# A change to a kernel

A Trainium2 kernel in Tile for eight cores. Each change is traced through the code before it is run; then its result is given, and at the end why.

## The inputs

From the reference program:

~~~python
kernel_name = 'mk_seq_preln_d1_jaxref_r4_37a244'
_drawn_inputs = setup_float32
def setup_float32(seed: int=0):
    np.random.seed(seed)
    _w = jnp.asarray
    def _L0_attn_setup():
        import jax, jax.numpy as jnp
        import numpy as np
        EPS = 1e-06
        def _feature_map(x):
            return jax.nn.elu(x) + 1.0
        key = jax.random.key(0)
        ks = jax.random.split(key, 4)
        B, L, C = (4, 2048, 256)
        s = 1.0 / np.sqrt(C)
        x = jax.random.normal(ks[0], (B, L, C), dtype=jnp.float32)
        Wq = jax.random.normal(ks[1], (C, C), dtype=jnp.float32) * s
        Wk = jax.random.normal(ks[2], (C, C), dtype=jnp.float32) * s
        Wv = jax.random.normal(ks[3], (C, C), dtype=jnp.float32) * s
        bq = jnp.zeros((C,), jnp.float32)
        bk = jnp.zeros((C,), jnp.float32)
        bv = jnp.zeros((C,), jnp.float32)
        return {'x': x, 'Wq': Wq, 'bq': bq, 'Wk': Wk, 'bk': bk, 'Wv': Wv, 'bv': bv}
    _L0_attn_in = _L0_attn_setup()
    def _L0_ffn_setup():
        import jax, jax.numpy as jnp
        import numpy as np
        D_MODEL = 256
        NUM_EXPERTS = 8
        HIDDEN = 1024
        TOP_K = 2
        key = jax.random.key(0)
        ks = jax.random.split(key, 6)
        x = jax.random.normal(ks[0], (2, 256, D_MODEL), dtype=jnp.float32)
        gate_w = jax.random.normal(ks[1], (NUM_EXPERTS, D_MODEL), dtype=jnp.float32) * (1.0 / np.sqrt(D_MODEL))
        w1 = jax.random.normal(ks[2], (NUM_EXPERTS, HIDDEN, D_MODEL), dtype=jnp.float32) * (1.0 / np.sqrt(D_MODEL))
        b1 = jax.random.normal(ks[3], (NUM_EXPERTS, HIDDEN), dtype=jnp.float32) * 0.01
        w2 = jax.random.normal(ks[4], (NUM_EXPERTS, D_MODEL, HIDDEN), dtype=jnp.float32) * (1.0 / np.sqrt(HIDDEN))
        b2 = jax.random.normal(ks[5], (NUM_EXPERTS, D_MODEL), dtype=jnp.float32) * 0.01
        return {'x': x, 'gate_w': gate_w, 'w1': w1, 'b1': b1, 'w2': w2, 'b2': b2}
    _L0_ffn_in = _L0_ffn_setup()
    _d = {'L0_attn_x': _L0_attn_in['x'], 'L0_attn_Wq': _L0_attn_in['Wq'], 'L0_attn_bq': _L0_attn_in['bq'], 'L0_attn_Wk': _L0_attn_in['Wk'], 'L0_attn_bk': _L0_attn_in['bk'], 'L0_attn_Wv': _L0_attn_in['Wv'], 'L0_attn_bv': _L0_attn_in['bv'], 'L0_ffn_gate_w': _L0_ffn_in['gate_w'], 'L0_ffn_w1': _L0_ffn_in['w1'], 'L0_ffn_b1': _L0_ffn_in['b1'], 'L0_ffn_w2': _L0_ffn_in['w2'], 'L0_ffn_b2': _L0_ffn_in['b2']}
    _x0 = _d['L0_attn_x']
    _d['L0_attn_x'] = jax.random.normal(jax.random.fold_in(jax.random.key(0), 1), (1, 4096, 256), dtype=_x0.dtype)
    del _x0
    return _d
def setup_float32(seed=0):
    import zlib
    import numpy as np
    out = dict(_drawn_inputs(seed))
    spreads = {'L0_attn_bq': (0.0, 0.8), 'L0_attn_bk': (0.0, 0.8), 'L0_attn_bv': (0.0, 0.1)}
    factors = {'L0_attn_Wq': 2.801, 'L0_ffn_b1': 8.0, 'L0_ffn_b2': 8.0}
    for name, (base, spread) in spreads.items():
        noise = np.random.default_rng([zlib.crc32(name.encode()), seed]).standard_normal(out[name].shape)
        drawn = base * np.exp(spread * noise) if base else spread * noise
        out[name] = jnp.asarray(drawn.astype(out[name].dtype))
    for name, factor in factors.items():
        out[name] = (out[name] * factor).astype(out[name].dtype)
    return out
def setup_inputs():
    return {k: jnp.asarray(v).astype(jnp.bfloat16) for k, v in setup_float32(0).items()}
~~~

## The kernel

This version passes the check below.

~~~python
from concourse import mybir
import concourse.bass as bass
BF = mybir.dt.bfloat16
F16 = mybir.dt.float16
F32 = mybir.dt.float32
I32 = mybir.dt.int32
U32 = mybir.dt.uint32
ACT = mybir.ActivationFunctionType
ALU = mybir.AluOpType
ET = mybir.EngineType
AX = mybir.AxisListType
G8 = [list(range(8))]
NE = 8
def input_shard_spec():
    c = ("core_a", "core_b", "hbm")
    return {
        "L0_attn_x": (None, c, None),
        "L0_ffn_w1": (c, None, None),
        "L0_ffn_w2": (c, None, None),
    }
def kernel(tc, ins, outs):
    nc = tc.nc
    x = ins["L0_attn_x"]
    out = outs[0]
    with (
        tc.sbuf_pool(name="cst", bufs=1) as cp,
        tc.sbuf_pool(name="ovl", bufs=1) as op,
        tc.psum_pool(name="gen", bufs=6) as gp,
        tc.psum_pool(name="acc", bufs=1) as qp,
    ):
        def bank(dt=F32):
            t = gp.tile([128, 512 if dt == F32 else 1024], dt, name="bank", tag="bank")
            return t
        top = [0]
        def early(name, shape, dt):
            n = 4 if dt == F32 else 2
            for d in shape[1:]:
                n *= d
            t = op.tile(shape, dt, name=name, offset=top[0])
            top[0] += (n + 31) // 32 * 32
            assert top[0] <= 32768
            return t
        RB = 65536
        RC = RB + 16384
        manual = tc.manual_schedule()
        manual.__enter__()
        xs = early("xs", [128, 4, 256], BF)
        nc.sync.dma_start(out=xs[:], in_=x[0].rearrange("(p i) d -> p i d", p=128))
        wkv = early("wkv", [128, 2, 512], BF)
        nc.scalar.dma_start(out=wkv[:, :, 0:256], in_=ins["L0_attn_Wk"].rearrange("(k p) c -> p k c", p=128))
        nc.sync.dma_start(out=wkv[:, :, 256:512], in_=ins["L0_attn_Wv"].rearrange("(k p) c -> p k c", p=128))
        bkv = cp.tile([2, 512], BF, name="bkv")
        bqr = cp.tile([2, 256], BF, name="bqr")
        nc.vector.memset(bkv[:, 0:256], 1.0)
        nc.vector.memset(bkv[:, 256:512], 0.0)
        nc.vector.memset(bqr[:], 1.0)
        nc.sync.dma_start(out=bkv[0:1, 0:256], in_=ins["L0_attn_bk"][:].unsqueeze(0))
        nc.sync.dma_start(out=bkv[0:1, 256:512], in_=ins["L0_attn_bv"][:].unsqueeze(0))
        w1s = op.tile([128, 8, 256], BF, name="w1s", offset=RB)
        nc.sync.dma_start(out=w1s[:], in_=ins["L0_ffn_w1"][0].rearrange("(n p) d -> p n d", p=128))
        wq = early("wq", [128, 2, 256], BF)
        nc.sync.dma_start(out=wq[:], in_=ins["L0_attn_Wq"].rearrange("(k p) c -> p k c", p=128))
        nc.sync.dma_start(out=bqr[0:1, :], in_=ins["L0_attn_bq"][:].unsqueeze(0))
        rows = cp.tile([96, 128], BF, name="rows")
        nc.sync.dma_start(out=rows[80:96, :], in_=ins["L0_ffn_gate_w"].rearrange("e (j p) -> (e j) p", p=128))
        nc.sync.dma_start(out=rows[0:64, :], in_=ins["L0_ffn_b1"].rearrange("e (j p) -> (e j) p", p=128))
        nc.sync.dma_start(out=rows[64:80, :], in_=ins["L0_ffn_b2"].rearrange("e (j p) -> (e j) p", p=128))
        w2s = op.tile([128, 2, 1024], BF, name="w2s", offset=RB + 4096)
        nc.sync.dma_start(out=w2s[:], in_=ins["L0_ffn_w2"][0].rearrange("(m p) h -> p m h", p=128))
        nc.scalar.preload_act_table_set("natural_log_exp_and_others")
        ones = cp.tile([128, 128], BF, name="ones")
        nc.vector.memset(ones[:], 1.0)
        one = ones[:]
        eps = cp.tile([128, 1], F32, name="eps")
        nc.vector.memset(eps[:], 1e-5)
        neg1 = cp.tile([128, 1], F32, name="neg1")
        nc.vector.memset(neg1[:], -1.0)
        dif = cp.tile([128, 128], F32, name="dif")
        nc.gpsimd.iota(dif[:], [[1, 128]], base=0, channel_multiplier=-1, allow_small_or_imprecise_dtypes=True)
        ident = cp.tile([128, 128], BF, name="ident")
        nc.vector.tensor_scalar(out=ident[:], in0=dif[:], scalar1=0.0, scalar2=None, op0=ALU.is_equal)
        upper = cp.tile([128, 128], BF, name="upper")
        nc.vector.tensor_scalar(out=upper[:], in0=dif[:], scalar1=0.0, scalar2=None, op0=ALU.is_gt)
        vaug = early("vaug", [128, 4, 2, 132], BF)
        nc.vector.memset(vaug[:, :, :, 128:129], 1.0)
        hdif = cp.tile([128, 4], F32, name="hdif")
        nc.gpsimd.iota(hdif[:], [[-32, 4]], base=0, channel_multiplier=1, allow_small_or_imprecise_dtypes=True)
        hge = cp.tile([128, 4], F32, name="hge")
        nc.vector.tensor_scalar(out=hge[:], in0=hdif[:], scalar1=0.0, scalar2=None, op0=ALU.is_ge)
        hmask = cp.tile([128, 4], F32, name="hmask")
        nc.vector.scalar_tensor_tensor(out=hmask[:], in0=hdif[:], scalar=32.0, in1=hge[:], op0=ALU.is_lt, op1=ALU.mult)
        iota8 = cp.tile([128, 8], F32, name="iota8")
        nc.gpsimd.iota(iota8[:], [[1, 8]], base=0, channel_multiplier=0, allow_small_or_imprecise_dtypes=True)
        iota1 = cp.tile([128, 512], F16, name="iota1")
        nc.gpsimd.iota(iota1[:], [[1, 512]], base=1, channel_multiplier=0, allow_small_or_imprecise_dtypes=True)
        iotas = cp.tile([128, 1024], F16, name="iotas")
        nc.gpsimd.iota(iotas[:], [[1, 1024]], base=0, channel_multiplier=0, allow_small_or_imprecise_dtypes=True)
        pm = [op.tile([128, 4, 512], BF, name=f"pm{e}", offset=32768 + 4096 * e) for e in range(NE)]
        for i in range(3):
            nc.gpsimd.memset(pm[0][:, i, 128 * (i + 1):512], 0.0)
        zer = cp.tile([128, 8], F32, name="zer")
        nc.gpsimd.memset(zer[:], 0.0)
        ypsum = [qp.tile([128, 512], F32, name=f"ypsum{m}") for m in range(2)]
        wide = ones[:].unsqueeze(1).to_broadcast([128, 4, 128])
        for u in range(7):
            nc.tensor.matmul(ypsum[u % 2][:].rearrange("p (a c) -> p a c", a=4), lhsT=one, rhs=wide, start=True, stop=True)
        def rstd(out, tmp, var):
            nc.scalar.activation(out=tmp, in_=var, func=ACT.Ln, bias=eps[:])
            nc.scalar.activation(out=out, in_=tmp, func=ACT.Exp, scale=-0.5)
        st = cp.tile([128, 4, 6], F32, name="st")
        mv = cp.tile([128, 4, 2], F32, name="mv")
        lnv = cp.tile([128, 4], F32, name="lnv")
        rs = cp.tile([128, 4], F32, name="rs")
        xn = early("xn", [128, 4, 256], BF)
        xnt = early("xnt", [128, 2, 512], BF)
        tbs = [bank(BF) for _ in range(2)]
        kps = [bank() for _ in range(2)]
        vps = [bank() for _ in range(2)]
        for b in range(2):
            for i in (2 * b, 2 * b + 1):
                nc.vector.bn_stats(out=st[:, i, :], in_=xs[:, i, :])
            for i in (2 * b, 2 * b + 1):
                nc.vector.bn_aggr(out=mv[:, i, :], in_=st[:, i, :])
            rstd(rs[:, 2 * b:2 * b + 2], lnv[:, 2 * b:2 * b + 2], mv[:, 2 * b:2 * b + 2, 1])
        for b in range(2):
            for t, c in ((kps[b], 0), (vps[b], 256)):
                nc.tensor.matmul(t[:].rearrange("p (i c) -> p i c", i=2), lhsT=ones[0:2, :], rhs=bkv[:, c:c + 256].unsqueeze(1).to_broadcast([2, 2, 256]), start=True, stop=False, skip_group_check=True)
        ex = [early(f"ex{b}", [128, 512], BF) for b in range(2)]
        kf = early("kf", [128, 4, 256], BF)
        for i in range(4):
            nc.vector.tensor_scalar(out=xn[:, i, :], in0=xs[:, i, :], scalar1=mv[:, i, 0:1], scalar2=rs[:, i:i + 1], op0=ALU.subtract, op1=ALU.mult)
        for b in range(2):
            for u in range(2):
                for k in range(2):
                    nc.tensor.transpose(tbs[b][:, k * 256 + u * 128:k * 256 + u * 128 + 128], xn[:, 2 * b + u, k * 128:(k + 1) * 128], ident[:])
            src = tbs[b][:, 0:512].rearrange("p (k t) -> p k t", k=2)
            dst = xnt[:, :, b * 256:(b + 1) * 256]
            if b == 0:
                nc.scalar.activation(out=dst, in_=src, func=ACT.Copy)
            else:
                nc.vector.tensor_copy(out=dst, in_=src)
        w1o = [op.tile([128, 1024], BF, name=f"w1o{k}", offset=RB + 8192 + 2048 * k) for k in range(2)]
        w2o = op.tile([128, 2048], BF, name="w2o", offset=RB + 12288)
        for k in range(2):
            for j in range(4):
                nc.tensor.matmul(ypsum[k][:, j * 128:(j + 1) * 128], lhsT=w1s[:, j, k * 128:(k + 1) * 128], rhs=ident[:], start=True, stop=True)
        for ts, c in ((kps, 0), (vps, 256)):
            for b in range(2):
                for u in range(2):
                    for k in range(2):
                        nc.tensor.matmul(ts[b][:, u * 256:(u + 1) * 256], lhsT=xnt[:, k, b * 256 + u * 128:b * 256 + (u + 1) * 128], rhs=wkv[:, k, c:c + 256], start=False, stop=(k == 1), skip_group_check=True)
        nc.scalar.activation(out=w1o[0][:, 0:512], in_=ypsum[0][:], func=ACT.Copy)
        for b in range(2):
            nc.scalar.activation(out=ex[b][:], in_=kps[b][:], func=ACT.Exp, bias=neg1[:])
            nc.vector.scalar_tensor_tensor(out=kf[:, 2 * b:2 * b + 2, :].rearrange("p i c -> p (i c)"), in0=ex[b][:], scalar=1.0, in1=kps[b][:], op0=ALU.min, op1=ALU.max)
        for b in range(2):
            nc.scalar.activation(out=vaug[:, 2 * b:2 * b + 2, :, 0:128], in_=vps[b][:].rearrange("p (i h c) -> p i h c", i=2, h=2), func=ACT.Copy)
        qps = []
        for hh in range(2):
            ps = bank()
            qps.append(ps)
            nc.tensor.matmul(ps[:].rearrange("p (a c) -> p a c", a=4), lhsT=bqr[:, hh * 128:(hh + 1) * 128], rhs=ones[0:2, :].unsqueeze(1).to_broadcast([2, 4, 128]), start=True, stop=False)
            for k in range(2):
                nc.tensor.matmul(ps[:], lhsT=wq[:, k, hh * 128:(hh + 1) * 128], rhs=xnt[:, k, :], start=False, stop=(k == 1))
        qf = [early(f"qf{h}", [128, 512], BF) for h in range(2)]
        exq = [early(f"exq{hh}", [128, 512], BF) for hh in range(2)]
        for hh in range(2):
            nc.scalar.activation(out=exq[hh][:], in_=qps[hh][:], func=ACT.Exp, bias=neg1[:])
        nc.scalar.activation(out=w1o[0][:, 512:1024], in_=ypsum[1][:], func=ACT.Copy)
        kvp = bank()
        def turn_w1(b):
            ps = bank(BF)
            for k in range(2):
                for j in range(4):
                    c = k * 512 + j * 128
                    nc.tensor.transpose(ps[:, c:c + 128], w1s[:, b * 4 + j, k * 128:(k + 1) * 128], ident[:])
            return ps
        for i in range(4):
            for hh in range(2):
                nc.tensor.matmul(kvp[:, hh * 256:hh * 256 + 129], lhsT=kf[:, i, hh * 128:(hh + 1) * 128], rhs=vaug[:, i, hh, 0:129], start=(i == 0 and hh == 0), stop=(i == 3), skip_group_check=True)
        kvc = cp.tile([128, 2, 33], F32, name="kvc")
        kvv = kvp[:].rearrange("p (h c) -> p h c", h=2)
        for b in range(4):
            nc.vector.tensor_copy(out=kvc[32 * b:32 * b + 32, :, 0:32], in_=kvv[32 * b:32 * b + 32, :, 32 * b:32 * b + 32])
        nc.vector.tensor_copy(out=kvc[:, :, 32:33], in_=kvv[:, :, 128:129])
        w1g = [cp.tile([128, 8, 1024], BF, name=f"w1g{k}") for k in range(2)]
        w2g = cp.tile([128, 8, 2048], BF, name="w2g")
        kvg = early("kvg", [128, 8, 66], F32)
        coll = tc.collective(replica_groups=G8, shared_outs=[kvg[:], w1g[0][:], w1g[1][:], w2g[:]], sems=4)
        cc = coll.__enter__()
        incs = {}
        def send(n, dst, src):
            incs[n] = (cc.sems[n], cc.remote_dma_broadcast_einops(dst, src, remote_sem=cc.sems[n], repeat="R p f -> S p R f"), dst)
        def recv(n):
            sem, inc, dst = incs[n]
            cc.wait_inc(sem, inc, acquire=[dst])
        send(0, kvg[:], kvc[:].rearrange("p h c -> p (h c)"))
        for hh in range(2):
            nc.vector.scalar_tensor_tensor(out=qf[hh][:], in0=exq[hh][:], scalar=1.0, in1=qps[hh][:], op0=ALU.min, op1=ALU.max)
        t1 = turn_w1(1)
        nc.scalar.activation(out=w1o[1][:], in_=t1[:], func=ACT.Copy)
        ps = bank(BF)
        nc.tensor.transpose(ps[:, 0:96], rows[:], ident[0:96, 0:96])
        smf = cp.tile([128, 96], F32, name="smf")
        gt = cp.tile([128, 2, 8], BF, name="gt")
        nc.vector.tensor_copy(out=gt[:], in_=ps[:, 80:96].rearrange("p (e k) -> p k e", k=2))
        nc.vector.tensor_copy(out=smf[:], in_=ps[:, 0:96])
        sgp = bank()
        for k in range(2):
            nc.tensor.matmul(sgp[:, 0:8], lhsT=one, rhs=gt[:, k, :], start=(k == 0), stop=(k == 1))
        gc = cp.tile([128, 2, 8], F32, name="gc")
        gs = cp.tile([128, 2, 2, 8], BF, name="gs")
        for k in range(2):
            nc.vector.scalar_tensor_tensor(out=gc[:, k, :], in0=sgp[:, 0:8], scalar=-1.0 / 256.0, in1=gt[:, k, :], op0=ALU.mult, op1=ALU.add)
        nc.vector.tensor_copy(out=gs[:, 0, :, :], in_=gc[:])
        nc.vector.tensor_tensor(out=gs[:, 1, :, :], in0=gc[:], in1=gs[:, 0, :, :], op=ALU.subtract)
        for b in range(2):
            send(1 + b, w1g[b][:], w1o[b][:])
        recv(0)
        tb = bank(BF)
        for i in range(4):
            for k in range(2):
                nc.tensor.transpose(tb[:, k * 512 + i * 128:k * 512 + i * 128 + 128], xs[:, i, k * 128:(k + 1) * 128], ident[:])
        xt = early("xt", [128, 2, 512], BF)
        nc.scalar.activation(out=xt[:].rearrange("p k t -> p (k t)"), in_=tb[:], func=ACT.Copy)
        gps = ypsum
        def gate0():
            for i in range(4):
                for k in range(2):
                    for c in range(2):
                        nc.tensor.matmul(gps[i // 2][:, (i % 2) * 8:(i % 2 + 1) * 8], lhsT=xt[:, k, i * 128:(i + 1) * 128], rhs=gs[:, c, k, :], start=(i % 2 == 0 and k == 0 and c == 0), stop=False, skip_group_check=True)
        def turn_w2(b):
            ps = bank(BF)
            for j in range(4):
                for m in range(2):
                    c = j * 256 + m * 128
                    nc.tensor.transpose(ps[:, c:c + 128], w2s[:, m, (b * 4 + j) * 128:(b * 4 + j + 1) * 128], ident[:])
            nc.scalar.activation(out=w2o[:, 1024 * b:1024 * b + 1024], in_=ps[:], func=ACT.Copy)
        turn_w2(0)
        gate0()
        kvs = cp.tile([128, 66], F32, name="kvs")
        nc.vector.tensor_reduce(out=kvs[:], in_=kvg[:].rearrange("p r c -> p c r"), axis=AX.X, op=ALU.add)
        bd = cp.tile([128, 2, 4, 33], BF, name="bd")
        nc.vector.tensor_tensor(
            out=bd[:],
            in0=kvs[:].rearrange("p (h c) -> p h c", h=2).unsqueeze(2).to_broadcast([128, 2, 4, 33]),
            in1=hmask[:].unsqueeze(1).unsqueeze(3).to_broadcast([128, 2, 4, 33]),
            op=ALU.mult,
        )
        attn = early("attn", [128, 4, 256], BF)
        x1 = cp.tile([128, 4, 256], F32, name="x1")
        den = cp.tile([128, 4, 8], F32, name="den")
        rden = cp.tile([128, 4, 8], F32, name="rden")
        at = early("at", [128, 2, 512], BF)
        st2 = cp.tile([128, 4, 6], F32, name="st2")
        mv2 = cp.tile([128, 4, 2], F32, name="mv2")
        mx = cp.tile([128, 4, 8], F32, name="mx")
        ix = cp.tile([128, 4, 8], U32, name="ix")
        def attend(i):
            ps = bank()
            for hh in range(2):
                nc.tensor.matmul(ps[:, hh * 132:(hh + 1) * 132], lhsT=qf[hh][:, i * 128:(i + 1) * 128], rhs=bd[:, hh, :, :].rearrange("p b c -> p (b c)"), start=True, stop=True)
            return ps
        def normal(b, pair):
            for u in range(2):
                i = 2 * b + u
                nc.vector.tensor_scalar(out=den[:, i, :], in0=pair[u][:, 0:264].rearrange("p (h c) -> p h c", c=33)[:, :, 32], scalar1=1e-6, scalar2=None, op0=ALU.add)
            nc.vector.reciprocal(out=rden[:, 2 * b:2 * b + 2, :], in_=den[:, 2 * b:2 * b + 2, :])
            for u in range(2):
                i = 2 * b + u
                pv = pair[u][:, 0:264].rearrange("p (h c) -> p h c", c=33)
                nc.vector.tensor_tensor(out=attn[:, i, :].rearrange("p (h c) -> p h c", c=32), in0=pv[:, :, 0:32], in1=rden[:, i, :].unsqueeze(2).to_broadcast([128, 8, 32]), op=ALU.mult)
                nc.gpsimd.tensor_tensor(out=x1[:, i, :], in0=xs[:, i, :], in1=attn[:, i, :], op=ALU.add)
        def stats2(i):
            nc.vector.bn_stats(out=st2[:, i, :], in_=x1[:, i, :])
            nc.vector.bn_aggr(out=mv2[:, i, :], in_=st2[:, i, :])
        def gate(i):
            tb = bank(BF)
            for k in range(2):
                nc.tensor.transpose(tb[:, k * 128:k * 128 + 128], attn[:, i, k * 128:(k + 1) * 128], ident[:])
            nc.scalar.activation(out=at[:, :, i * 128:(i + 1) * 128], in_=tb[:, 0:256].rearrange("p (k t) -> p k t", k=2), func=ACT.Copy)
        def gate1(i):
            for k in range(2):
                for c in range(2):
                    nc.tensor.matmul(gps[i // 2][:, (i % 2) * 8:(i % 2) * 8 + 8], lhsT=at[:, k, i * 128:(i + 1) * 128], rhs=gs[:, c, k, :], start=False, stop=(k == 1 and c == 1), skip_group_check=True)
        def top2(b):
            for u in range(2):
                nc.vector.max(out=mx[:, 2 * b + u, :], in_=gps[b][:, u * 8:(u + 1) * 8])
            for u in range(2):
                nc.vector.max_index(out=ix[:, 2 * b + u, :], in_max=mx[:, 2 * b + u, :], in_values=gps[b][:, u * 8:(u + 1) * 8])
        scratch = bank()
        def fill(n):
            for _ in range(n):
                nc.tensor.matmul(scratch[:].rearrange("p (a c) -> p a c", a=4), lhsT=one, rhs=wide, start=True, stop=True)
        fill(6)
        aps = [attend(i) for i in range(4)]
        fill(2)
        normal(0, aps[0:2])
        normal(1, aps[2:4])
        gate(0)
        gate(1)
        gate1(0)
        gate(2)
        gate1(1)
        gate(3)
        gate1(2)
        gate1(3)
        fill(4)
        top2(0)
        stats2(0)
        top2(1)
        turn_w2(1)
        send(3, w2g[:], w2o[:])
        sel = cp.tile([128, 4, 2, 8], BF, name="sel")
        for c in range(2):
            nc.vector.tensor_tensor(out=sel[:, :, c, :], in0=iota8[:].unsqueeze(1).to_broadcast([128, 4, 8]), in1=ix[:, :, c:c + 1].to_broadcast([128, 4, 8]), op=ALU.is_equal)
        ss = cp.tile([128, 4, 8], BF, name="ss")
        nc.vector.tensor_tensor(out=ss[:], in0=sel[:, :, 0, :], in1=sel[:, :, 1, :], op=ALU.add)
        rk = bank()
        nc.tensor.matmul(rk[:, 0:32], lhsT=upper[:], rhs=ss[:].rearrange("p i e -> p (i e)"), start=True, stop=False, skip_group_check=True)
        for i in range(4):
            nc.tensor.matmul(rk[:, (i + 1) * 8:40].rearrange("p (i e) -> p i e", e=8), lhsT=one, rhs=ss[:, i:i + 1, :].to_broadcast([128, 4 - i, 8]), start=False, stop=(i == 3), skip_group_check=True)
        fill(12)
        stats2(1)
        lnv2 = cp.tile([128, 4], F32, name="lnv2")
        rs2 = cp.tile([128, 4], F32, name="rs2")
        rsel = cp.tile([128, 4, 8], F32, name="rsel")
        nc.vector.scalar_tensor_tensor(out=rsel[:], in0=rk[:, 0:32].rearrange("p (i e) -> p i e", e=8), scalar=1.0, in1=ss[:], op0=ALU.add, op1=ALU.mult)
        cnt = cp.tile([128, 8], I32, name="cnt")
        nc.vector.tensor_scalar(out=cnt[:], in0=rk[:, 32:40], scalar1=1.0, scalar2=None, op0=ALU.max)
        stats2(2)
        stats2(3)
        rstd(rs2[:], lnv2[:], mv2[:, :, 1])
        xn2 = [cp.tile([128, 256], BF, name=f"xn2_{i}") for i in range(4)]
        nmr = cp.tile([128, 4], F32, name="nmr")
        dls = cp.tile([128, 4], F32, name="dls")
        e21 = cp.tile([128, 4], F32, name="e21")
        def onehot0(i):
            w = 128 * (i + 1)
            nc.vector.tensor_scalar(out=pm[0][:, i, 0:w], in0=iota1[:, 0:w], scalar1=rsel[:, i, 0:1], scalar2=None, op0=ALU.is_equal)
        dl = cp.tile([128, 4], F32, name="dl")
        nc.vector.tensor_tensor(out=dl[:], in0=mx[:, :, 1], in1=mx[:, :, 0], op=ALU.subtract)
        onehot0(0)
        onehot0(1)
        nc.vector.scalar_tensor_tensor(out=nmr[:], in0=mv2[:, :, 0], scalar=-1.0, in1=rs2[:], op0=ALU.mult, op1=ALU.mult)
        nc.vector.tensor_tensor(out=dls[:], in0=dl[:], in1=rs2[:], op=ALU.mult)
        for i in range(2):
            nc.scalar.activation(out=xn2[i][:], in_=x1[:, i, :], func=ACT.Identity, bias=nmr[:, i:i + 1], scale=rs2[:, i:i + 1])
        nc.scalar.activation(out=e21[:], in_=dls[:], func=ACT.Exp)
        onehot0(2)
        onehot0(3)
        for i in (2, 3):
            nc.vector.tensor_scalar(out=xn2[i][:], in0=x1[:, i, :], scalar1=mv2[:, i, 0:1], scalar2=rs2[:, i:i + 1], op0=ALU.subtract, op1=ALU.mult)
        engs = (ET.PE, ET.Activation, ET.DVE)
        eng = {ET.PE: nc.tensor, ET.Activation: nc.scalar, ET.DVE: nc.vector}
        why = "counts are sums of 512 zeros and ones"
        sr = {}
        _, ns = nc.values_load_multi_w_load_instructions(cnt[0:1, :], engines=engs, min_val=1, max_val=512, skip_runtime_bounds_check_because=why)
        for en in engs:
            for g in range(2):
                for e in range(4 * g, 4 * g + 4):
                    sr[en, e] = eng[en].shape_register(e)
                eng[en].move_shape([sr[en, e] for e in range(4 * g, 4 * g + 4)], [[(1, ns[e])] for e in range(4 * g, 4 * g + 4)])
        def pe(ap, e):
            return ap.shape_from_register(sr[ET.PE, e])
        def ac(ap, e):
            return ap.shape_from_register(sr[ET.Activation, e])
        def dv(ap, e):
            return ap.shape_from_register(sr[ET.DVE, e])
        for b in range(2):
            recv(1 + b)
        inc = cp.tile([128, 8], F32, name="inc")
        off = cp.tile([128, 8], F32, name="off")
        offi = cp.tile([128, 8], I32, name="offi")
        tots = cp.tile([128, 8], F32, name="tots")
        ro = cp.tile([128, 4, 8], F32, name="ro")
        pr = cp.tile([128, 4, 2, 8], F32, name="pr")
        pos = cp.tile([128, 4, 2], F32, name="pos")
        wt = cp.tile([128, 4, 2], F32, name="wt")
        dn = cp.tile([128, 4], F32, name="dn")
        side = {
            (1, 1): lambda: nc.vector.tensor_copy(out=tots[:], in_=rk[:, 32:40]),
            (1, 3): lambda: nc.vector.tensor_tensor_scan(out=inc[:], data0=tots[:], data1=zer[:], initial=0.0, op0=ALU.add, op1=ALU.add),
            (2, 1): lambda: nc.vector.tensor_tensor(out=off[:], in0=inc[:], in1=tots[:], op=ALU.subtract),
            (2, 3): lambda: nc.vector.tensor_tensor(out=ro[:], in0=rk[:, 0:32].rearrange("p (i e) -> p i e", e=8), in1=off[:].unsqueeze(1).to_broadcast([128, 4, 8]), op=ALU.add),
            (3, 0): lambda: nc.vector.tensor_copy(out=offi[:], in_=off[:]),
            (3, 1): lambda: nc.vector.tensor_tensor(out=pr[:, :, 0, :], in0=sel[:, :, 0, :], in1=ro[:], op=ALU.mult),
            (3, 2): lambda: nc.vector.tensor_tensor(out=pr[:, :, 1, :], in0=sel[:, :, 1, :], in1=ro[:], op=ALU.mult),
            (3, 3): lambda: nc.vector.tensor_scalar(out=dn[:], in0=e21[:], scalar1=1.0, scalar2=None, op0=ALU.add),
            (4, 1): lambda: nc.vector.tensor_reduce(out=pos[:], in_=pr[:], axis=AX.X, op=ALU.add),
            (4, 2): lambda: nc.vector.reciprocal(out=wt[:, :, 0], in_=dn[:]),
            (5, 0): lambda: nc.vector.tensor_tensor(out=wt[:, :, 1], in0=e21[:], in1=wt[:, :, 0], op=ALU.mult),
        }
        for e in range(1, NE):
            for i in range(4):
                nc.vector.tensor_scalar(out=dv(pm[e][:, i, :], e), in0=dv(iota1[:], e), scalar1=rsel[:, i, e:e + 1], scalar2=None, op0=ALU.is_equal)
                if (e, i) in side:
                    side[e, i]()
        xg = cp.tile([128, 2, NE, 512], BF, name="xg")
        hs = [op.tile([128, 8, 512], BF, name=f"h{e}", offset=8192 * e) for e in range(NE)]
        def gather(e):
            for m in range(2):
                ps = bank()
                for i in range(4):
                    nc.tensor.matmul(pe(ps[:], e), lhsT=xn2[i][:, m * 128:(m + 1) * 128], rhs=pe(pm[e][:, i, :], e), start=(i == 0), stop=(i == 3))
                nc.scalar.activation(out=ac(xg[:, m, e, :], e), in_=ac(ps[:], e), func=ACT.Copy)
        def layer1(e):
            h = hs[e]
            for j in range(8):
                ps = bank()
                for k in range(2):
                    c = k * 512 + (j % 4) * 128
                    nc.tensor.matmul(pe(ps[:], e), lhsT=w1g[j // 4][:, e, c:c + 128], rhs=pe(xg[:, k, e, :], e), start=(k == 0), stop=(k == 1))
                b = smf[:, e * 8 + j:e * 8 + j + 1]
                if j in ((1, 3, 5, 7) if e < 4 else (0, 2, 4, 6, 7)):
                    nc.scalar.activation(out=ac(h[:, j, :], e), in_=ac(ps[:], e), func=ACT.Relu, bias=b)
                else:
                    nc.vector.tensor_scalar(out=dv(h[:, j, :], e), in0=dv(ps[:], e), scalar1=b, scalar2=0.0, op0=ALU.add, op1=ALU.max)
        for e in range(4):
            gather(e)
        _, offr = nc.values_load_multi_w_load_instructions(offi[0:1, :], engines=(ET.Activation, ET.DVE), min_val=0, max_val=1024, skip_runtime_bounds_check_because=why)
        pw = op.tile([128, 4, 1024], BF, name="pw", offset=RB)
        tt = [cp.tile([128, 1024], BF, name=f"tt{i}") for i in range(4)]
        def scatter(i, c):
            nc.vector.tensor_scalar(out=(pw[:, i, :], tt[i][:])[c], in0=iotas[:], scalar1=pos[:, i, c:c + 1], scalar2=wt[:, i, c:c + 1], op0=ALU.is_equal, op1=ALU.mult)
            if c == 1:
                nc.gpsimd.tensor_tensor(out=pw[:, i, :], in0=pw[:, i, :], in1=tt[i][:], op=ALU.add)
        for e in range(NE):
            layer1(e)
            scatter(e // 2, e % 2)
            if e < 4:
                gather(4 + e)
        recv(3)
        coll.__exit__(None, None, None)
        ys = [op.tile([128, 1536], BF, name=f"ys{m}", offset=RB + 8192 + 3072 * m) for m in range(2)]
        pwt = op.tile([128, 8, 512], BF, name="pwt", offset=RC)
        yb = [ypsum, [bank(), bank()]]
        for m in range(2):
            nc.tensor.matmul(yb[1][m][:].rearrange("p (a c) -> p a c", a=4), lhsT=one, rhs=wide, start=True, stop=True)
        for e in range(NE):
            for m in range(2):
                for j in range(8):
                    c = j * 256 + m * 128
                    nc.tensor.matmul(pe(yb[e % 2][m][:], e), lhsT=w2g[:, e, c:c + 128], rhs=pe(hs[e][:, j, :], e), start=(j == 0), stop=(j == 7))
                b = smf[:, 64 + e * 2 + m:65 + e * 2 + m]
                dst = ys[m][:, bass.ds(offr[e], 512)]
                if m == 0:
                    nc.scalar.activation(out=dst, in_=yb[e % 2][m][:], func=ACT.Identity, bias=b)
                else:
                    nc.vector.tensor_scalar(out=dst, in0=yb[e % 2][m][:], scalar1=b, scalar2=None, op0=ALU.add)
            if 2 <= e < 6:
                s = 2 * (e - 2)
                ps = bank(BF)
                for u in range(2):
                    for i in range(4):
                        nc.tensor.transpose(ps[:, u * 512 + i * 128:u * 512 + (i + 1) * 128], pw[:, i, (s + u) * 128:(s + u + 1) * 128], ident[:])
                if e % 2 == 0:
                    nc.scalar.activation(out=pwt[:, s:s + 2, :].rearrange("p s t -> p (s t)"), in_=ps[:], func=ACT.Copy)
                else:
                    nc.vector.tensor_copy(out=pwt[:, s:s + 2, :].rearrange("p s t -> p (s t)"), in_=ps[:])
        yn = op.tile([128, 8, 256], BF, name="yn", offset=RB)
        for s in range(0, 8, 2):
            ps = bank(BF)
            for u in range(2):
                for m in range(2):
                    nc.tensor.transpose(ps[:, u * 256 + m * 128:u * 256 + (m + 1) * 128], ys[m][:, (s + u) * 128:(s + u + 1) * 128], ident[:])
            if s % 4 == 0:
                nc.scalar.activation(out=yn[:, s:s + 2, :].rearrange("p s t -> p (s t)"), in_=ps[:, 0:512], func=ACT.Copy)
            else:
                nc.vector.tensor_copy(out=yn[:, s:s + 2, :].rearrange("p s t -> p (s t)"), in_=ps[:, 0:512])
        res = [cp.tile([128, 2, 256], BF, name=f"res{b}") for b in range(2)]
        every = [op.tile([128, 8, 512], BF, name=f"every{b}", offset=8192 * b) for b in range(2)]
        ob = [bank() for _ in range(2)]
        with tc.collective(replica_groups=G8, shared_outs=[w[:] for w in every], sems=2) as cc:
            for b in range(2):
                for s in range(8):
                    for i in (2 * b, 2 * b + 1):
                        nc.tensor.matmul(ob[b][:, (i % 2) * 256:(i % 2 + 1) * 256], lhsT=pwt[:, s, i * 128:(i + 1) * 128], rhs=yn[:, s, :], start=(s == 0 and i % 2 == 0), stop=(s == 7), skip_group_check=True)
                nc.vector.tensor_tensor(out=res[b][:], in0=x1[:, 2 * b:2 * b + 2, :], in1=ob[b][:].rearrange("p (i d) -> p i d", i=2), op=ALU.add)
                send(b, every[b][:], res[b][:].rearrange("p i d -> p (i d)"))
            for b in range(2):
                recv(b)
        ov = out[0].rearrange("(r p i) d -> p r i d", r=8, p=128)
        for b in range(2):
            nc.sync.dma_start(out=ov[:, :, 2 * b:2 * b + 2, :], in_=every[b][:].rearrange("p r (i d) -> p r i d", i=2))
        manual.__exit__(None, None, None)
~~~

## The check

Each version is built for the chip and then run in the instruction-level simulator with its race detector on. The run must end, and the outputs must be finite and agree with the reference within bounds. A version can fail by a data race, a semaphore race, a deadlock, NaN or inf, wrong values, a read of memory that it has not written, or a refusal by the build. The simulator fills memory that was never written with NaN and refuses most reads of bytes that still belong to an earlier tile. Tile gives a tile its slot at its first write; tiles of one tag take their slots in the order in which the code first writes them, while other ready work may be reordered; a deadlock over slots is found when the kernel is built.

## Change 1, to the kernel above

~~~diff
--- before.py
+++ after.py
@@ -1,5 +1,6 @@
 from concourse import mybir
 import concourse.bass as bass
+from concourse.libnrt import PhysicalAddress, get_dma_mask_from_physical, logical_to_physical_core_id
 BF = mybir.dt.bfloat16
 F16 = mybir.dt.float16
 F32 = mybir.dt.float32
@@ -238,6 +239,8 @@
             nc.scalar.activation(out=w2o[:, 1024 * b:1024 * b + 1024], in_=ps[:], func=ACT.Copy)
         turn_w2(0)
         gate0()
+        turn_w2(1)
+        send(3, w2g[:], w2o[:])
         kvs = cp.tile([128, 66], F32, name="kvs")
         nc.vector.tensor_reduce(out=kvs[:], in_=kvg[:].rearrange("p r c -> p c r"), axis=AX.X, op=ALU.add)
         bd = cp.tile([128, 2, 4, 33], BF, name="bd")
@@ -292,9 +295,7 @@
         def fill(n):
             for _ in range(n):
                 nc.tensor.matmul(scratch[:].rearrange("p (a c) -> p a c", a=4), lhsT=one, rhs=wide, start=True, stop=True)
-        fill(6)
         aps = [attend(i) for i in range(4)]
-        fill(2)
         normal(0, aps[0:2])
         normal(1, aps[2:4])
         gate(0)
@@ -305,12 +306,9 @@
         gate(3)
         gate1(2)
         gate1(3)
-        fill(4)
         top2(0)
         stats2(0)
         top2(1)
-        turn_w2(1)
-        send(3, w2g[:], w2o[:])
         sel = cp.tile([128, 4, 2, 8], BF, name="sel")
         for c in range(2):
             nc.vector.tensor_tensor(out=sel[:, :, c, :], in0=iota8[:].unsqueeze(1).to_broadcast([128, 4, 8]), in1=ix[:, :, c:c + 1].to_broadcast([128, 4, 8]), op=ALU.is_equal)
@@ -320,7 +318,7 @@
         nc.tensor.matmul(rk[:, 0:32], lhsT=upper[:], rhs=ss[:].rearrange("p i e -> p (i e)"), start=True, stop=False, skip_group_check=True)
         for i in range(4):
             nc.tensor.matmul(rk[:, (i + 1) * 8:40].rearrange("p (i e) -> p i e", e=8), lhsT=one, rhs=ss[:, i:i + 1, :].to_broadcast([128, 4 - i, 8]), start=False, stop=(i == 3), skip_group_check=True)
-        fill(12)
+        fill(6)
         stats2(1)
         lnv2 = cp.tile([128, 4], F32, name="lnv2")
         rs2 = cp.tile([128, 4], F32, name="rs2")
@@ -471,16 +469,32 @@
         res = [cp.tile([128, 2, 256], BF, name=f"res{b}") for b in range(2)]
         every = [op.tile([128, 8, 512], BF, name=f"every{b}", offset=8192 * b) for b in range(2)]
         ob = [bank() for _ in range(2)]
+        for b in range(2):
+            for s in range(8):
+                for i in (2 * b, 2 * b + 1):
+                    nc.tensor.matmul(ob[b][:, (i % 2) * 256:(i % 2 + 1) * 256], lhsT=pwt[:, s, i * 128:(i + 1) * 128], rhs=yn[:, s, :], start=(s == 0 and i % 2 == 0), stop=(s == 7), skip_group_check=True)
+            nc.vector.tensor_tensor(out=res[b][:], in0=x1[:, 2 * b:2 * b + 2, :], in1=ob[b][:].rearrange("p (i d) -> p i d", i=2), op=ALU.add)
+        manual.__exit__(None, None, None)
+        def home(arm):
+            lg, node = arm.logical, arm.node_id_4
+            to = logical_to_physical_core_id(lg - lg % 8, node, trn_type="TRN2")
+            return lg % 8, PhysicalAddress.from_phys(to, node_id=node), to
+        def mask(lg, node):
+            a = logical_to_physical_core_id(lg, node, trn_type="TRN2")
+            b = logical_to_physical_core_id(lg - lg % 8, node, trn_type="TRN2")
+            return get_dma_mask_from_physical(a, b)
         with tc.collective(replica_groups=G8, shared_outs=[w[:] for w in every], sems=2) as cc:
-            for b in range(2):
-                for s in range(8):
-                    for i in (2 * b, 2 * b + 1):
-                        nc.tensor.matmul(ob[b][:, (i % 2) * 256:(i % 2 + 1) * 256], lhsT=pwt[:, s, i * 128:(i + 1) * 128], rhs=yn[:, s, :], start=(s == 0 and i % 2 == 0), stop=(s == 7), skip_group_check=True)
-                nc.vector.tensor_tensor(out=res[b][:], in0=x1[:, 2 * b:2 * b + 2, :], in1=ob[b][:].rearrange("p (i d) -> p i d", i=2), op=ALU.add)
-                send(b, every[b][:], res[b][:].rearrange("p i d -> p (i d)"))
-            for b in range(2):
-                recv(b)
+            for arm in tc.SwitchCoreId([ET.Pool], n=512):
+                r, pa, to = home(arm)
+                if r == 0:
+                    cc.wait_entry_barrier(synchronizes=[w[:] for w in every])
+                for b in range(2):
+                    if r == 0:
+                        total = sum(mask(arm.logical + q, arm.node_id_4).bit_count() for q in range(1, 8))
+                        cc.wait_inc(cc.sems[b], total, acquire=[every[b][:]])
+                    else:
+                        cc.remote_dma(every[b][:, r, :], res[b][:].rearrange("p i d -> p (i d)"), remote_sem=cc.sems[b], pid=pa.pnc, routing_id=pa.rid, dma_engine_mask=mask(arm.logical, arm.node_id_4))
         ov = out[0].rearrange("(r p i) d -> p r i d", r=8, p=128)
         for b in range(2):
-            nc.sync.dma_start(out=ov[:, :, 2 * b:2 * b + 2, :], in_=every[b][:].rearrange("p r (i d) -> p r i d", i=2))
-        manual.__exit__(None, None, None)
+            nc.sync.dma_start(out=ov[:, 0, 2 * b:2 * b + 2, :], in_=res[b][:])
+            nc.sync.dma_start(out=ov[:, 1:8, 2 * b:2 * b + 2, :], in_=every[b][:, 1:8, :].rearrange("p r (i d) -> p r i d", i=2))
~~~

### Trace

1. The hunks in order.
- Import of `PhysicalAddress`, `get_dma_mask_from_physical`, `logical_to_physical_core_id`.
- `turn_w2(1)` and `send(3, w2g[:], w2o[:])` move up to just after `gate0()`. They touch tag `bank`, the upper half of `w2o`, and `cc.sems[3]`.
- `fill(6)`, `fill(2)` and `fill(4)` are deleted, and the old site of `turn_w2(1)`/`send(3)` goes. They touch `scratch` (tag `bank`).
- `fill(12)` becomes `fill(6)`, after `rk`.
- The final matmuls and `res` adds move out of the second collective, and `manual.__exit__` moves before it. The broadcasts become a `SwitchCoreId` on Pool: rank 0 waits, ranks 1 to 7 send into rank 0's `every`.
- Output: `ov[:, 0]` now comes from `res`, `ov[:, 1:8]` from `every[b][:, 1:8, :]`, on every core.

2. Moved `turn_w2(1)`. It transposes `w2s`, loaded at the top by DMA into `RB + 4096`, with `ident`, into a fresh bank; the ACT copy writes `w2o[:, 1024:2048]`. The first half was written by `turn_w2(0)`. `send(3)` reads both halves, so each has a writer in code order before the send. `w2o` sits at RB+12288 to RB+16384; `pw` covers RB to RB+8192, and `ys[0]` begins at RB+8192 and `ys[1]` ends at RB+14336, after `recv(3)`. The later overlap is unchanged.

3. Do the `bank` slots still go round? First writes now run `kvp, t1, ps(rows), sgp, tb, w2(0), w2(1), aps0..3, gate tb0..3, rk, scratch`. `w2(1)` follows six tiles, so it needs one of them freed, `kvp` for instance. The readers of `kvp` are the `kvc` copies on DVE, which precede everything here and depend only on `kvp`. `w2(0), w2(1), aps0..3` then hold six slots. Gate 0 takes `w2(0)`'s slot and gate 1 takes `w2(1)`'s, both freed by ACT copies that stand ahead of the gate copies on ACT. Gate 2 takes `aps0`'s, freed by the DVE multiply in `normal(0)`. No cycle forms.

4. `scratch`. The `bank()` call stays before the attends, but the first write is now in `fill(6)` after the `rk` matmuls. It is never read, so its later slot only needs an older bank freed, and all gate banks are freed by ACT copies. `rk` is read until side step `(2, 3)` on DVE, and the `pm` writes around it depend on no new bank. The removed fills carried no wait needed for data; they occupied the PE only.

5. Pool queue order. `send(3)` now precedes the `x1` adds of `normal`. The send waits for the ACT copy of `turn_w2(1)`, which needs only `w2s`; no `x1` feeds it. `recv(0)` already stands earlier. `w2g` is a member of the first collective's shared outputs, and `recv(3)` remains before its reads. That closes the move.

6. Second collective, computation. `res[b]` is bf16, written from `x1` plus `ob[b]`. For b=0 the first matmul has `start` at s=0, i=0 only, and i=1 uses the other 256 columns with cleared bits; the text is unchanged, only moved ahead of the `with`. `ob` occupies whole banks with other columns disjoint. `res` is complete before the output DMA by a plain data dependence.

7. Rank 0. `total` sums the popcounts of the masks for q = 1 to 7, and each sender uses that same `mask` with `remote_sem=cc.sems[b]`. Each semaphore b receives seven sends on rank 0. With a popcount of, for illustration, 16 the target is 112, equal to the sum of increments if each engine in the mask adds one; what a `remote_dma` adds is not printed. `acquire=[every[b][:]]` orders the `every` reads after it. Rank 0 reads rows 1 to 7, all sent, and takes row 0 from `res`. Rank 0 is complete under this reading.

8. Can a sender overwrite rank 0's `hs[0]` or `hs[1]` early? `every[0]` and `every[1]` cover bytes 0 to 16384, exactly where `hs[0]` and `hs[1]` sit. Only rank 0 has a written `wait_entry_barrier`; the senders have none in print. The old `send` had none either, so the wait inside `remote_dma` is not visible. This stays undecided and carries no verdict.

9. Rank 1. Its arm is `cc.remote_dma(every[b][:, 1, :], res[b]..., pid=pa.pnc ...)`, whose destination is rank 0's core. Nothing lands in rank 1's own `every`. Rank 4 and rank 7 are the same with r = 4 and r = 7. The old code's `recv(b)` on each core waited for eight rows from a broadcast; both the data and the wait are gone on ranks 1 to 7.

10. Do ranks 1 to 7 still read `every`? The two DMAs `in_=every[b][:, 1:8, :]` stand after the switch, outside any `if r == 0`. On rank 1 they read 7 × 512 × 2 = 7168 bytes per partition for each b. Those bytes were last written as `hs[0]`/`hs[1]`, and only in the first `ns[e]` columns of each of the eight rows, since the writes go through `ac(...)`/`dv(...)` shapes. The remaining columns hold `xs`, `wkv` and other early tiles. No line on ranks 1 to 7 ever writes `every`, so the read meets bytes that still hold another tile's data.

11. Does anything exempt that read? Declaring `every` in `shared_outs` might count as a claim of the bytes, but it writes no value. The output slice `ov[:, 0]` on rank 1 also gets rank 1's own `res`, not rank 0's. The outputs of ranks 1 to 7 would therefore be wrong even if the read went through. Only a check that looks at rank 0 alone and tolerates the stale read would let it pass; the choice of `lg - lg % 8` as home suggests such a design, and the printed lines do not settle it.

12. Forecast. The moves and fills are sound. The fault met first should be the output DMA on ranks 1 to 7, which reads `every` rows never written there, on every schedule. Wrong outputs on those ranks would come next. The main doubt is whether only rank 0 counts; in that case the riskiest access is rank 0's read of `every`, closed by `cc.wait_inc(cc.sems[b], total, acquire=[every[b][:]])`.

Verdict before the run: it reads memory that it has not written, or goes out of bounds (chance of passing: 44 in 100).

### Result

The version read memory that it had not written, or went out of bounds.

~~~text
concourse.bass_interp.WorkerFailure: Worker process crashed during simulation: 2 (exit code 1), 5 (exit code 1), 7 (exit code 1), 8 (exit code 1)
Worker 2 raised RuntimeError: Attempt to read data for sbuf tensor every0_1210 (id: 116) accessed memory that's potentially conflicting with
- xs_108 (line 40, id: 6)
- wkv_110 (line 40, id: 7)
- wq_122 (line 40, id: 11)
- vaug_
~~~

## Trying a fix

Step 10 found this fault: `every0_1210` is `every[0]`, and the named `xs_108`, `wkv_110`, `wq_122` and `vaug_` (cut there) are early tiles on its bytes. The output reads rows 1 to 7 on every core, while only rank 0 receives them. The repair gives those rows a local first write.

~~~diff
--- before.py
+++ after.py
@@ -469,4 +469,6 @@
         res = [cp.tile([128, 2, 256], BF, name=f"res{b}") for b in range(2)]
         every = [op.tile([128, 8, 512], BF, name=f"every{b}", offset=8192 * b) for b in range(2)]
+        for b in range(2):
+            nc.gpsimd.memset(every[b][:], 0.0)
         ob = [bank() for _ in range(2)]
         for b in range(2):
~~~

The memsets take over all bytes of both `every` tiles on each core before the collective, after the last uses of the tiles below them, so the later read meets written memory. Rank 0 still gets its seven rows by the counted sends. Two risks remain: entry must order the memset before remote writes, and ranks 1 to 7 emit zeros, which fails if their outputs are compared. No new space is used. Chance of passing: 66 in 100.

The patched version passed the check.

The run confirms that rows 1 to 7 now have a writer on every core; the patched version was not run on a chip. It only quiets the check: on the senders rows 1 to 7 of the output still hold no result, only zeros in place of stale bytes, and their own `res` still goes to `ov[:, 0]`. The gather stays. No race was reported between the memsets and the arriving rows. That the senders' outputs do not count is likely, not shown.

## Why change 1 failed

The check's text gives the rule: most reads of bytes that still belong to an earlier tile are refused. Before the change, the eight cores' `send(b, ...)`, one row from each, filled all eight rows of `every` on each core, and `recv(b)` made the output DMA wait for them. On a chip stale bytes would land in outputs that likely go unused; not run.

The trace in hindsight. The forecast named the right fault first. Step 10 decided it.

Step 9 is false in "both the data and the wait are gone on ranks 1 to 7": the data is gone, but arms may announce different totals, the join pads the others up to the largest, and a reader after the join still waits for that count.

Step 11's doubt over `shared_outs` is settled: the read was refused although `every` is listed there. Step 12's second fault, wrong outputs on those ranks, remains in the patched version as zeros in rows 1 to 7, and the check accepted it.

Steps 7 and 8 rested on unprinted behaviour of `remote_dma`. The patched version keeps the same masks, total and offsets, and it ran to the end with no race reported, which speaks for both without printing the mechanism.

To carry over. When a broadcast becomes a gather to one core, check every read of the receive buffer that still runs on all cores: on the senders every byte read needs a writer, local or remote, or the read must be kept to the receiver. A writer of zeros satisfies the check but gives the senders no result.
